# A change to a kernel

A Trainium2 kernel in Tile for eight cores. Each change is traced through the code before it is run; then its result is given, and at the end why.

## The inputs

From the reference program:

~~~python
kernel_name = 'mk_audio_tower_d1_tok_audfeat512_r4_d1231c'
~~~

The reference program's inputs, by name, type and shape, before any split over the cores:

~~~text
x: bfloat16 [32, 256, 128]
L0_tok_W: bfloat16 [640, 128]
L0_tok_b: bfloat16 [128]
L0_attn_w_qkv: bfloat16 [128, 384]
L0_attn_w_out: bfloat16 [128, 128]
L0_attn_b_out: bfloat16 [128]
L0_attn_gamma: bfloat16 [128]
L0_attn_beta: bfloat16 [128]
L0_ffn_Wr: bfloat16 [128, 8]
L0_ffn_br: bfloat16 [8]
L0_ffn_W1: bfloat16 [8, 128, 128]
L0_ffn_b1: bfloat16 [8, 128]
L0_ffn_W2: bfloat16 [8, 128, 128]
L0_ffn_b2: bfloat16 [8, 128]
~~~

## The kernel

This version passes the check below.

~~~python
import functools
import concourse.bass as bass
import concourse.tile as tile
from concourse import mybir
from concourse.libnrt import (
    PhysicalAddress,
    get_dma_mask_from_physical,
    logical_to_physical_core_id,
)
from concourse.masks import make_identity
BF = mybir.dt.bfloat16
F32 = mybir.dt.float32
ALU = mybir.AluOpType
ACTF = mybir.ActivationFunctionType
AX = mybir.AxisListType
EPS = 1e-5
NB = 4
E = 8
BIG = 1e30
WARM2 = 3
RMIN, RMAX = 1e-30, 1e25
ORDER = """
1P 2P 0P 0D 0P 0P 1D 1P 2D 2P 0D 0A 1D 1A 0D 0A 0A 2D 2A 3P 3D 3P 1D 1A 1A 0D 2D 1D 0P 0D 2A 3D 0A 3A 0D 1P 1D
1D 2A 0G 0P 0A 0D 0P 0A 0G 0A 0G 2D 2P 2D 1G 1P 1A 0P 1D 0A 0G 0A 1P 0G 0P 2D 2G 2P 3D 3A 3A 3D 3P 1A 0D 0D 1G
1A 2A 2D 0P 0A 1G 1P 3D 0P 1A 1G 1A 1G 3D 3G 3P 0D 0D 0D 0A 0A 0D 2P 2A 1P 2G 2A 2G 2P 2A 2G 1D 1D 1P 0P 0D 0P
1D 1P 1D 3A 3D 2A 2G 3P 3A 0D 1D 1D 1A 2P 3G 3A 3G 3P 0D 0D 2D 2D 2P 1A 1D 1P 3A 3G 2D 2P 1D 1P 2D 2D 3A 3G 1D
2D 2A 2A 1D 1D 1D 1D 1A 2D 3P 3D 3D 3D 3D 3D 1P 1A 2P 1P 2A 2P 1P 1A 2D 2D 2D 3P 3D 1P 2D 2D 2A 2P 2D 1A 1P 1A
1A 1D 2P 2P 2A 0D 0D 0A 3P 2P 2A 3D 3P 3D 3D 2P 2A 2A 2D 1P 3D 1D 0P 3A 3A 3D 2P 3P 0A 0P 3D 3P 3D 3D 3D 3D 0P
0A 0P 0A 3D 3A 3P 0P 0A 3D 3P 3P 3A 3P 3A 3P 3A 0D 0D 2D 0P 0D 3A 3D 3P 3D
"""
def input_shard_spec():
    return {"x": (("core_a", "core_b", "hbm"), None, None)}
def route(arm):
    rank = arm.logical % 8
    src = logical_to_physical_core_id(arm.logical, arm.node_id_4, trn_type="TRN2")
    dst = logical_to_physical_core_id(arm.logical - rank, arm.node_id_4, trn_type="TRN2")
    mask = get_dma_mask_from_physical(src, dst)
    return rank, PhysicalAddress.from_phys(dst), mask
def total_from(node_id):
    t = 0
    d = logical_to_physical_core_id(0, node_id, trn_type="TRN2")
    for r in range(1, 8):
        s = logical_to_physical_core_id(r, node_id, trn_type="TRN2")
        t += bin(get_dma_mask_from_physical(s, d)).count("1")
    return t
def kernel(tc, ins, outs):
    ins = {k: v[tuple(slice(None) for _ in v.shape)] for k, v in ins.items()}
    nc = tc.nc
    out = outs[0][:, :, :]
    from contextlib import ExitStack
    with ExitStack() as es:
        cp = es.enter_context(tc.sbuf_pool(name="const", bufs=1))
        wp = es.enter_context(tc.sbuf_pool(name="work", bufs=4))
        ps_sc = es.enter_context(tc.psum_pool(name="psc", bufs=2))
        ps_mm = es.enter_context(tc.psum_pool(name="pmm", bufs=4))
        def const(shape, dt, name):
            return cp.tile(shape, dt, name=name)
        xv = ins["x"].rearrange("b (p j) f -> b p j f", j=2)
        xl = []
        for b in range(NB):
            t = const([128, 2, 128], BF, f"xl{b}")
            xl.append(t)
        wsrc = const([128, 512], BF, "wsrc")
        nc.vector.memset(wsrc[:], 0.0)
        wps = ps_mm.tile([128, 512], F32, name="wps", tag="mm")
        for _ in range(6):
            nc.tensor.matmul(wps[:], lhsT=wsrc[:, 0:128], rhs=wsrc[:], start=True, stop=True)
        BR = const([128, 2, 128], BF, "BR")
        nc.vector.memset(BR[:], 0.0)
        E0 = const([128, 128], BF, "E0")
        nc.vector.memset(E0[:], 0.0)
        nc.vector.memset(E0[0:1, :], 1.0)
        ident = const([128, 128], BF, "ident")
        make_identity(nc, ident[:])
        Wt = const([128, 5, 128], BF, "Wt")
        wqkv = const([128, 384], BF, "wqkv")
        gb = const([128, 2], BF, "gb")
        wout = const([128, 128], BF, "wout")
        W1 = const([128, E, 128], BF, "W1")
        W2 = const([128, E, 128], BF, "W2")
        Wr = const([128, E], BF, "Wr")
        brr = const([128, E], BF, "brr")
        nc.vector.memset(brr[:], 0.0)
        b1r = const([E, E, 128], BF, "b1r")
        B2 = const([128, 128], BF, "B2")
        nc.sync.dma_start(out=Wt[:], in_=ins["L0_tok_W"].rearrange("(k f) u -> f k u", f=128))
        nc.scalar.dma_start(out=xl[0][:], in_=xv[0])
        nc.scalar.preload_act_table_set("natural_log_exp_and_others")
        nc.sync.dma_start(out=BR[0:1, 0, :], in_=ins["L0_tok_b"].unsqueeze(0))
        nc.sync.dma_start(out=xl[1][:], in_=xv[1])
        nc.sync.dma_start(out=gb[:, 0:1], in_=ins["L0_attn_gamma"].unsqueeze(1))
        nc.sync.dma_start(out=gb[:, 1:2], in_=ins["L0_attn_beta"].unsqueeze(1))
        nc.sync.dma_start(out=wqkv[:], in_=ins["L0_attn_w_qkv"][:, :])
        nc.sync.dma_start(out=xl[2][:], in_=xv[2])
        nc.sync.dma_start(out=wout[:], in_=ins["L0_attn_w_out"][:, :])
        nc.sync.dma_start(out=xl[3][:], in_=xv[3])
        nc.sync.dma_start(out=BR[0:1, 1, :], in_=ins["L0_attn_b_out"].unsqueeze(0))
        nc.sync.dma_start(out=W1[:], in_=ins["L0_ffn_W1"].rearrange("e h f -> h e f"))
        nc.sync.dma_start(out=Wr[:], in_=ins["L0_ffn_Wr"][:, :])
        nc.sync.dma_start(out=brr[0:1, :], in_=ins["L0_ffn_br"].unsqueeze(0))
        nc.sync.dma_start(
            out=b1r[:].rearrange("p e f -> p (e f)"),
            in_=ins["L0_ffn_b1"].rearrange("e f -> (e f)").partition_broadcast(E),
        )
        nc.sync.dma_start(out=W2[:], in_=ins["L0_ffn_W2"].rearrange("e f h -> f e h"))
        nc.gpsimd.memset(B2[:], 0.0)
        nc.sync.dma_start(out=B2[0:E, :], in_=ins["L0_ffn_b2"][:, :])
        epst = const([128, 2], F32, "epst")
        nc.vector.memset(epst[:, 0:1], EPS)
        nc.vector.memset(epst[:, 1:2], EPS * EPS)
        xT = []
        for b in range(NB):
            t = const([128, 2, 130], BF, f"xT{b}")
            nc.vector.memset(t[:, :, 128:130], 0.0)
            xT.append(t)
        Wqp = const([128, 2, 4, 2, 16], BF, "Wqp")
        nc.vector.memset(Wqp[:], 0.0)
        vaug = []
        for b in range(NB):
            t = const([128, 2, 8, 17], BF, f"vaug{b}")
            nc.gpsimd.memset(t[:], 1.0)
            vaug.append(t)
        gbf = const([128, 2], F32, "gbf")
        w8 = const([128, E], F32, "w8")
        LB = const([128, E, 128], BF, "LB")
        oh = [const([128, 2, 128], BF, f"oh{b}") for b in range(NB)]
        def prep_attn():
            wq = wqkv[:, 0:128].rearrange("d (r s i) -> d r s i", r=4, s=2)
            for par in range(2):
                nc.gpsimd.tensor_copy(Wqp[:, par, :, par, :], wq[:, :, par, :])
        def prep_ffn():
            for e in range(E):
                nc.gpsimd.memset(w8[:, e : e + 1], float(E - e))
            for b in range(NB):
                nc.gpsimd.memset(oh[b][:], 0.0)
            nc.gpsimd.memset(LB[:], 0.0)
            nc.gpsimd.affine_select(
                out=LB[0:E], in_=b1r[:], pattern=[[-1, E], [0, 128]],
                compare_op=ALU.is_equal, fill=-BIG, base=0, channel_multiplier=1,
            )
        rlall = const([128, NB, 2, 8], F32, "rlall")
        cmask = const([128, 128], F32, "cmask")
        qTs = [const([128, 2, 256], BF, f"qT{b}") for b in range(NB)]
        kTs = [const([128, 256], BF, f"kT{b}") for b in range(NB)]
        hs = [const([128, 2, 128], F32, f"hs{b}") for b in range(NB)]
        hx = [const([128, 2, 128], F32, f"hx{b}") for b in range(NB)]
        h2 = [const([128, 2, 128], F32, f"h2{b}") for b in range(NB)]
        ot = [const([128, 2, 128], BF, f"ot{b}") for b in range(NB)]
        xnT = [const([128, 256], BF, f"xnT{b}") for b in range(NB)]
        x2T = [const([128, 2, 128], BF, f"x2T{b}") for b in range(NB)]
        def S(eng, dur, acq=(), rel=(), name=None, dep=None):
            return (eng if isinstance(eng, tuple) else (eng,), dur, acq, rel, name, dep)
        def copy_on(e, o, i):
            if e == "A":
                nc.scalar.activation(o, i, ACTF.Identity)
            else:
                nc.vector.tensor_copy(o, i)
        def front(b):
            yield S("P", 0.14, ("mm",))
            tp = ps_mm.tile([128, 2, 128], BF, name="tp", tag="mm")
            for j in range(2):
                nc.tensor.transpose(tp[:, j, :], xl[b][:, j, :], ident[:])
            yield S("D", 0.2, (), ("mm",))
            nc.vector.tensor_copy(xT[b][:, :, 0:128], tp[:])
            if b == 0:
                yield S("P", 1.2, dep=())
                for _ in range(WARM2):
                    nc.tensor.matmul(wps[:], lhsT=wsrc[:, 0:128], rhs=wsrc[:], start=True, stop=True)
            yield S("P", 0.8, ("mm",))
            cv = ps_mm.tile([128, 2, 128], F32, name="cv", tag="mm")
            for j in range(2):
                for k in range(5):
                    par, off = (j + k) % 2, (j + k) // 2
                    nc.tensor.matmul(
                        cv[:, j, :], lhsT=xT[b][:, par, off : off + 128], rhs=Wt[:, k, :],
                        start=(k == 0), stop=False,
                    )
                nc.tensor.matmul(cv[:, j, :], lhsT=E0[:], rhs=BR[:, 0, :], start=False, stop=True)
            yield S("D", 0.4)
            st = wp.tile([128, 2, 6], F32, name="st", tag="st")
            mv = wp.tile([128, 2, 2], F32, name="mv", tag="mv")
            for j in range(2):
                nc.vector.bn_stats(st[:, j, :], cv[:, j, :])
            yield S("A", 0.27, (), ("mm",), name="hs")
            nc.scalar.activation(hs[b][:], cv[:], ACTF.Identity)
            yield S("D", 0.15)
            for j in range(2):
                nc.vector.bn_aggr(mv[:, j, :], st[:, j, :])
            yield S("A", 0.38)
            lnv = wp.tile([128, 2, 2], F32, name="lnv", tag="lnv")
            nc.scalar.activation(lnv[:, 0, :], mv[:, :, 1], ACTF.Ln, bias=epst[:, 0:1])
            nc.scalar.activation(lnv[:, 1, :], mv[:, :, 1], ACTF.Ln, bias=epst[:, 1:2], scale=1.0 + EPS)
            yield S("A", 0.1, name="rc")
            rc = wp.tile([128, 2, 2], F32, name="rc", tag="rc")
            nc.scalar.activation(rc[:], lnv[:], ACTF.Exp, scale=-0.5)
            yield S("D", 0.52, name="xn")
            xn = wp.tile([128, 2, 128], BF, name="xn", tag="xn")
            for j in range(2):
                nc.vector.tensor_scalar(
                    xn[:, j, :], hs[b][:, j, :], mv[:, j, 0:1], rc[:, 1, j : j + 1], ALU.subtract, ALU.mult
                )
            yield S("P", 0.14, ("mm",), name="tq")
            tq = ps_mm.tile([128, 2, 128], BF, name="tq", tag="mm")
            for j in range(2):
                nc.tensor.transpose(tq[:, j, :], xn[:, j, :], ident[:])
            if b == 0:
                yield S("D", 0.07, dep=("xn",))
                nc.vector.tensor_copy(gbf[:], gb[:])
            e = yield S(("D", "A"), 0.45, (), ("mm",), name="xnT", dep=("tq",))
            xo = xnT[b][:].rearrange("d (p j) -> d j p", j=2)
            if e == "A":
                nc.scalar.activation(xo, tq[:], ACTF.Identity, bias=gbf[:, 1:2], scale=gbf[:, 0:1])
            else:
                nc.vector.tensor_scalar(xo, tq[:], gbf[:, 0:1], gbf[:, 1:2], ALU.mult, ALU.add)
            yield S("D", 0.14, name="nm", dep=("rc",))
            nm = wp.tile([128, 2], F32, name="nm", tag="nm")
            nc.vector.scalar_tensor_tensor(nm[:], mv[:, :, 0], -1.0, rc[:, 0, :], ALU.mult, ALU.mult)
            s1 = wp.tile([128, 2], F32, name="s1", tag="s1")
            nc.vector.tensor_scalar(s1[:], rc[:, 0, :], 1.0, None, ALU.add)
            yield S("G", 0.84, dep=("nm",))
            for j in range(2):
                nc.gpsimd.tensor_scalar(
                    hx[b][:, j, :], hs[b][:, j, :], s1[:, j : j + 1], nm[:, j : j + 1], ALU.mult, ALU.add
                )
            yield S("P", 0.55, ("mm", "mm"), name="qkv", dep=("xnT",))
            kv = ps_mm.tile([128, 512], F32, name="kv", tag="mm")
            qp = ps_mm.tile([128, 512], F32, name="qp", tag="mm")
            nc.tensor.matmul(kv[:, 0:256], lhsT=wqkv[:, 128:256], rhs=xnT[b][:], start=True, stop=True)
            for s in range(2):
                nc.tensor.matmul(
                    kv[:, 256 + 128 * s : 384 + 128 * s], lhsT=xnT[b][:, 128 * s : 128 * s + 128],
                    rhs=wqkv[:, 256:384], start=True, stop=True,
                )
            for par in range(2):
                nc.tensor.matmul(
                    qp[:, 256 * par : 256 * par + 256],
                    lhsT=Wqp[:, par].rearrange("d r s i -> d (r s i)"), rhs=xnT[b][:],
                    start=True, stop=True,
                )
            yield S("A", 0.48, (), ("mm",), name="qT", dep=("qkv",))
            nc.scalar.activation(qTs[b][:].rearrange("d a t -> d (a t)"), qp[:], ACTF.Identity)
            yield S("D", 0.66, (), ("mm",), name="kT", dep=("qkv",))
            nc.vector.tensor_copy(kTs[b][:], kv[:, 0:256])
            nc.vector.tensor_copy(
                vaug[b][:, :, :, 0:16], kv[:, 256:512].rearrange("p (s h i) -> p s h i", s=2, h=8)
            )
        seen = []
        ones = const([128, 1], BF, "ones")
        nc.vector.memset(ones[:], 1.0)
        okmine = const([1, 8], F32, "okmine")
        okall = const([1, 8, 8], F32, "okall")
        def guard():
            rlf = rlall[:].rearrange("p b t h -> p (b t h)")
            yield S("D", 0.26)
            lim = wp.tile([128, 2], F32, name="lim", tag="lim")
            nc.vector.tensor_reduce(out=lim[:, 0:1], in_=rlf, axis=AX.X, op=ALU.min)
            nc.vector.tensor_reduce(out=lim[:, 1:2], in_=rlf, axis=AX.X, op=ALU.max)
            yield S("D", 0.14)
            okl = wp.tile([128, 2], F32, name="okl", tag="okl")
            nc.vector.tensor_scalar(okl[:, 0:1], lim[:, 0:1], RMIN, None, ALU.is_gt)
            nc.vector.tensor_scalar(okl[:, 1:2], lim[:, 1:2], RMAX, None, ALU.is_lt)
            yield S("D", 0.09)
            okb = wp.tile([128, 8], BF, name="okb", tag="okb")
            nc.vector.tensor_tensor(
                okb[:], okl[:, 0:1].to_broadcast([128, 8]), okl[:, 1:2].to_broadcast([128, 8]), ALU.mult
            )
            yield S("P", 0.1, ("mm",))
            pf = ps_mm.tile([1, 8], F32, name="pf", tag="mm")
            nc.tensor.matmul(pf[:], lhsT=ones[:], rhs=okb[:], start=True, stop=True)
            yield S("D", 0.1, (), ("mm",))
            nc.vector.tensor_copy(okmine[:], pf[:])
        def attn(b, safe=False):
            qT, kT, va = qTs[b], kTs[b], vaug[b]
            PT = wp.tile([128, 2, 4, 384], BF, name="PT", tag="PT")
            def probs(par, u, sc):
                nc.scalar.activation(PT[:, par, 2 * u : 2 * u + 2, :], sc[:, :, 0:384], ACTF.Exp, scale=0.25)
            def select(par, u):
                blk = PT[:, par, 2 * u : 2 * u + 2, :]
                diag = blk.rearrange("p h (a c) -> p h a c", a=3)[:, :, 0:3:2, :]
                nc.gpsimd.affine_select(
                    out=diag, in_=diag, pattern=[[0, 2], [0, 2], [1, 128]],
                    compare_op=ALU.is_ge, fill=0.0, base=0, channel_multiplier=-1,
                )
            for par in () if safe else range(2):
                yield S("P", 0.42, ("sc", "sc"), name=f"s{par}", dep=() if par == 0 else (f"e01",))
                sa = ps_sc.tile([128, 2, 512], F32, name="sa", tag="sc")
                sb = ps_sc.tile([128, 2, 512], F32, name="sb", tag="sc")
                dst = [sa[:, 0], sa[:, 1], sb[:, 0], sb[:, 1]]
                for r in range(4):
                    rows = slice(32 * r, 32 * r + 32)
                    nc.tensor.matmul(
                        dst[r][:, 0:256], lhsT=kT[rows, 0:128], rhs=qT[rows, par, :],
                        start=True, stop=True, tile_position=(32 * r, 0),
                    )
                for r in range(4):
                    rows = slice(32 * r, 32 * r + 32)
                    nc.tensor.matmul(
                        dst[r][:, 256:384], lhsT=kT[rows, 128:256], rhs=qT[rows, par, 128:256],
                        start=True, stop=True, tile_position=(32 * r, 0),
                    )
                for u in range(2):
                    yield S("A", 0.7, (), ("sc",), name=f"e{par}{u}", dep=(f"s{par}",))
                    probs(par, u, (sa, sb)[u])
                    yield S("G", 0.58, name=f"g{par}{u}", dep=(f"e{par}{u}",))
                    select(par, u)
            for par in range(2) if safe else ():
                for r in range(4):
                    rows = slice(32 * r, 32 * r + 32)
                    sn = ps_sc.tile([128, 2, 512], F32, name="sn", tag="sc")
                    nc.tensor.matmul(
                        sn[:, 0, 0:128], lhsT=qT[rows, par, 0:128], rhs=kT[rows, 0:128],
                        start=True, stop=True, tile_position=(32 * r, 0),
                    )
                    nc.tensor.matmul(
                        sn[:, 0, 128:384], lhsT=qT[rows, par, 128:256], rhs=kT[rows, 0:256],
                        start=True, stop=True, tile_position=(32 * r, 0),
                    )
                    sm = wp.tile([128, 384], F32, name="sm", tag="sm")
                    nc.vector.tensor_tensor(sm[:, 0:128], sn[:, 0, 0:128], cmask[:], ALU.add)
                    nc.vector.tensor_copy(sm[:, 128:256], sn[:, 0, 128:256])
                    nc.vector.tensor_tensor(sm[:, 256:384], sn[:, 0, 256:384], cmask[:], ALU.add)
                    mm = wp.tile([128, 2], F32, name="mm", tag="mmx")
                    nc.vector.reduce_max(out=mm[:, 0:1], in_=sm[:, 0:128], axis=AX.X)
                    nc.vector.reduce_max(out=mm[:, 1:2], in_=sm[:, 128:384], axis=AX.X)
                    nb = wp.tile([128, 2], F32, name="nb", tag="nbx")
                    nc.vector.tensor_scalar(nb[:], mm[:], -0.25, None, ALU.mult)
                    pn = wp.tile([128, 384], BF, name="pn", tag="pn")
                    nc.scalar.activation(pn[:, 0:128], sm[:, 0:128], ACTF.Exp, scale=0.25, bias=nb[:, 0:1])
                    nc.scalar.activation(pn[:, 128:384], sm[:, 128:384], ACTF.Exp, scale=0.25, bias=nb[:, 1:2])
                    tn = ps_mm.tile([128, 3, 128], BF, name="tn", tag="mm")
                    for i in range(3):
                        nc.tensor.transpose(tn[:, i, :], pn[:, 128 * i : 128 * i + 128], ident[:])
                    nc.vector.tensor_copy(PT[:, par, r, :], tn[:].rearrange("p i s -> p (i s)"))
            yield S("P", 0.68, ("mm",), dep=("g11",))
            O = ps_mm.tile([128, 2, 8, 17], F32, name="O", tag="mm")
            for par in range(2):
                for r in range(4):
                    h = 2 * r + par
                    P = PT[:, par, r, :]
                    nc.tensor.matmul(O[:, 0, h, :], lhsT=P[:, 0:128], rhs=va[:, 0, h, :], start=True, stop=True)
                    nc.tensor.matmul(O[:, 1, h, :], lhsT=P[:, 128:256], rhs=va[:, 0, h, :], start=True, stop=False)
                    nc.tensor.matmul(O[:, 1, h, :], lhsT=P[:, 256:384], rhs=va[:, 1, h, :], start=False, stop=True)
            yield S("D", 0.17)
            rl = rlall[:, b]
            nc.vector.reciprocal(rl, O[:, :, :, 16])
            yield S("D", 0.33, (), ("mm",), name="On")
            On = wp.tile([128, 2, 8, 16], BF, name="On", tag="On")
            nc.vector.tensor_tensor(
                On[:], O[:, :, :, 0:16], rl.unsqueeze(3).to_broadcast([128, 2, 8, 16]), ALU.mult
            )
            seen.append(b)
            if len(seen) == NB:
                yield from guard()
            yield S("P", 0.14, ("mm",), dep=None if safe else ("On",))
            to = ps_mm.tile([128, 256], BF, name="to", tag="mm")
            for s in range(2):
                nc.tensor.transpose(to[:, 128 * s : 128 * s + 128], On[:, s].rearrange("p h i -> p (h i)"), ident[:])
            e = yield S(("D", "A"), (0.2, 0.265), (), ("mm",))
            OT = wp.tile([128, 256], BF, name="OT", tag="OT")
            copy_on(e, OT[:], to[:])
            yield S("P", 0.28, ("mm",))
            pj = ps_mm.tile([128, 2, 128], F32, name="pj", tag="mm")
            OTv = OT[:].rearrange("d (p j) -> d j p", j=2)
            for j in range(2):
                nc.tensor.matmul(pj[:, j, :], lhsT=OTv[:, j, :], rhs=wout[:], start=True, stop=False)
                nc.tensor.matmul(pj[:, j, :], lhsT=E0[:], rhs=BR[:, 1, :], start=False, stop=True)
            yield S("D", 0.33, (), ("mm",))
            nc.vector.tensor_tensor(h2[b][:], pj[:], hx[b][:], ALU.add)
            yield S("D", 0.4)
            st = wp.tile([128, 2, 6], F32, name="st2", tag="st2")
            mv = wp.tile([128, 2, 2], F32, name="mv2", tag="mv2")
            for j in range(2):
                nc.vector.bn_stats(st[:, j, :], h2[b][:, j, :])
            yield S("D", 0.15)
            for j in range(2):
                nc.vector.bn_aggr(mv[:, j, :], st[:, j, :])
            yield S("A", 0.19)
            lnv = wp.tile([128, 2], F32, name="lnv2", tag="lnv2")
            nc.scalar.activation(lnv[:], mv[:, :, 1], ACTF.Ln, bias=epst[:, 0:1])
            yield S("A", 0.1)
            rc = wp.tile([128, 2], F32, name="rc2", tag="rc2")
            nc.scalar.activation(rc[:], lnv[:], ACTF.Exp, scale=-0.5)
            yield S("D", 0.52)
            x2 = wp.tile([128, 2, 128], BF, name="x2", tag="x2")
            for j in range(2):
                nc.vector.tensor_scalar(
                    x2[:, j, :], h2[b][:, j, :], mv[:, j, 0:1], rc[:, j : j + 1], ALU.subtract, ALU.mult
                )
            yield S("P", 0.14, ("mm",))
            tx = ps_mm.tile([128, 2, 128], BF, name="tx", tag="mm")
            for j in range(2):
                nc.tensor.transpose(tx[:, j, :], x2[:, j, :], ident[:])
            e = yield S(("D", "A"), (0.2, 0.265), (), ("mm",))
            copy_on(e, x2T[b][:], tx[:])
            yield from ffn(b)
        def ffn(b):
            xt = x2T[b]
            yield S("P", 0.12, ("mm",))
            lg = ps_mm.tile([128, 2, E], F32, name="lg", tag="mm")
            for i in range(2):
                nc.tensor.matmul(lg[:, i, :], lhsT=xt[:, i, :], rhs=Wr[:], start=True, stop=False)
                nc.tensor.matmul(lg[:, i, :], lhsT=E0[:], rhs=brr[:], start=False, stop=True)
            yield S("D", 0.08, name="mx")
            mx = wp.tile([128, 2], F32, name="mx", tag="mx")
            nc.vector.reduce_max(out=mx[:], in_=lg[:], axis=AX.X)
            yield S("D", 0.28, name="sq")
            sq = wp.tile([128, 2, E], F32, name="sq", tag="sq")
            for i in range(2):
                nc.vector.scalar_tensor_tensor(
                    sq[:, i, :], lg[:, i, :], mx[:, i : i + 1], w8[:], ALU.is_ge, ALU.mult
                )
            yield S("D", 0.09, (), ("mm",), name="d")
            d = wp.tile([128, 2, E], F32, name="d", tag="d")
            nc.vector.tensor_tensor(d[:], lg[:], mx[:].unsqueeze(2).to_broadcast([128, 2, E]), ALU.subtract)
            yield S("D", 0.09, dep=("sq",))
            ms = wp.tile([128, 2], F32, name="ms", tag="ms")
            nc.vector.reduce_max(out=ms[:], in_=sq[:], axis=AX.X)
            yield S("D", 0.09, name="oh")
            nc.vector.tensor_tensor(
                oh[b][:, :, 0:E], sq[:], ms[:].unsqueeze(2).to_broadcast([128, 2, E]), ALU.is_equal
            )
            yield S("A", 0.1, dep=("d",), name="ex")
            ex = wp.tile([128, 2, E], F32, name="ex", tag="ex")
            nc.scalar.activation(ex[:], d[:], ACTF.Exp)
            yield S("P", 0.14, ("mm",), dep=("oh",))
            tm = ps_mm.tile([128, 2, 128], BF, name="tm", tag="mm")
            for i in range(2):
                nc.tensor.transpose(tm[:, i, :], oh[b][:, i, :], ident[:])
            e = yield S(("D", "A"), (0.2, 0.265), (), ("mm",), name="M")
            M = wp.tile([128, 2, 128], BF, name="M", tag="M")
            copy_on(e, M[:], tm[:])
            h1s, hps = [], []
            def up(ep):
                hp = ps_mm.tile([128, 2, 256], F32, name="hp", tag="mm")
                for u in range(2):
                    e = 2 * ep + u
                    nc.tensor.matmul(hp[:, u, :], lhsT=W1[:, e, :], rhs=xt[:], start=True, stop=False)
                    nc.tensor.matmul(hp[:, u, :], lhsT=LB[:, e, :], rhs=M[:], start=False, stop=True)
                hps.append(hp)
            yield S("P", 0.54, ("mm",), name="u0")
            up(0)
            for ep in range(4):
                if ep < 3:
                    yield S("P", 0.54, ("mm",), name=f"u{ep + 1}", dep=(f"u{ep}",))
                    up(ep + 1)
                e = yield S(("A", "D"), (0.48, 0.6), (), ("mm",), dep=(f"u{ep}",), name=f"r{ep}")
                h1 = wp.tile([128, 2, 256], BF, name="h1", tag=f"h1{ep}")
                if e == "A":
                    nc.scalar.activation(h1[:], hps[ep][:], ACTF.Relu)
                else:
                    nc.vector.tensor_scalar(h1[:], hps[ep][:], 0.0, None, ALU.max)
                h1s.append(h1)
            yield S("D", 0.18, dep=("ex",))
            se = wp.tile([128, 2], F32, name="se", tag="se")
            nc.vector.reduce_sum(out=se[:], in_=ex[:], axis=AX.X)
            G = wp.tile([128, 2], F32, name="G", tag="G")
            nc.vector.reciprocal(G[:], se[:])
            yield S("P", 1.2, ("mm",), dep=("r2", "r3"))
            y = ps_mm.tile([128, 2, 128], F32, name="y", tag="mm")
            for i in range(2):
                nc.tensor.matmul(y[:, i, :], lhsT=M[:, i, :], rhs=B2[:], start=True, stop=False)
                for e in range(E):
                    nc.tensor.matmul(
                        y[:, i, :], lhsT=h1s[e // 2][:, e % 2, 128 * i : 128 * i + 128], rhs=W2[:, e, :],
                        start=False, stop=(e == E - 1),
                    )
            yield S("D", 0.52, (), ("mm",))
            for j in range(2):
                nc.vector.scalar_tensor_tensor(
                    ot[b][:, j, :], y[:, j, :], G[:, j : j + 1], h2[b][:, j, :], ALU.mult, ALU.add
                )
        def batch(b):
            yield from front(b)
            yield from attn(b)
        def keep_warm(n):
            wt = ps_mm.tile([128, 512], F32, name="wt", tag="mm")
            for _ in range(n):
                nc.tensor.matmul(wt[:], lhsT=wsrc[:, 0:128], rhs=wsrc[:], start=True, stop=True)
        def follow(chains, order):
            live = [[g, next(g)] for g in chains]
            for w in order.split():
                if w[0] == "w":
                    keep_warm(int(w[1:]))
                    continue
                c = live[int(w[0])]
                assert w[1] in c[1][0], (w, c[1])
                try:
                    c[1] = c[0].send(w[1])
                except StopIteration:
                    c[1] = None
            assert all(c[1] is None for c in live)
        prep_attn()
        prep_ffn()
        engines = {
            mybir.EngineType.PE, mybir.EngineType.Activation, mybir.EngineType.DVE, mybir.EngineType.Pool,
        }
        with tc.manual_schedule(engines=engines):
            follow([batch(b) for b in range(NB)], ORDER)
        rv = [const([128, 7, 256], BF, f"rv{b}") for b in range(NB)]
        ov = out.rearrange("(r b) (p j) f -> b p r (j f)", b=NB, j=2)
        same = all(
            logical_to_physical_core_id(lg, 0, trn_type="TRN2") == logical_to_physical_core_id(lg, 1, trn_type="TRN2")
            for lg in range(128)
        )
        n = 128 if same else 512
        with tc.collective(
            replica_groups=[list(range(8))], shared_outs=[t[:] for t in rv] + [okall[:]], sems=NB + 1
        ) as cc:
            inc = cc.remote_dma_broadcast_einops(
                okall[:], okmine[:], remote_sem=cc.sems[NB], repeat="R p f -> S p R f"
            )
            cc.wait_inc(cc.sems[NB], inc, acquire=[okall[:]])
            for arm in tc.SwitchCoreId([mybir.EngineType.Pool, mybir.EngineType.SP], n=n):
                rank, pa, mask = route(arm)
                if rank != 0:
                    for b in range(NB):
                        cc.remote_dma(
                            rv[b][:, rank - 1, :], ot[b][:].rearrange("p j f -> p (j f)"),
                            remote_sem=cc.sems[b], pid=pa.pnc, routing_id=pa.rid, dma_engine_mask=mask,
                        )
                else:
                    for b in range(NB):
                        nc.sync.dma_start(out=ov[b, :, 0, :], in_=ot[b][0:126].rearrange("p j f -> p (j f)"))
                        cc.wait_inc(cc.sems[b], total_from(arm.node_id_4), acquire=[rv[b][:]])
                        nc.sync.dma_start(out=ov[b, :, 1:8, :], in_=rv[b][0:126])
        oksum = const([1, 1], F32, "oksum")
        nc.vector.reduce_sum(out=oksum[:], in_=okall[:].rearrange("p r f -> p (r f)"), axis=AX.X)
        badi = const([1, 1], mybir.dt.int32, "badi")
        nc.vector.tensor_scalar(badi[:], oksum[:], 8 * 8 * 128 - 0.5, None, ALU.is_lt)
        bad = nc.values_load(badi[:], min_val=0, max_val=1)
        with tc.If(bad > 0):
            nc.gpsimd.memset(cmask[:], 0.0)
            nc.gpsimd.affine_select(
                out=cmask[:], in_=cmask[:], pattern=[[-1, 128]], compare_op=ALU.is_ge,
                fill=-BIG, base=0, channel_multiplier=1,
            )
            for b in range(NB):
                g = attn(b, safe=True)
                st_ = next(g)
                while True:
                    try:
                        st_ = g.send(st_[0][0])
                    except StopIteration:
                        break
            oall = const([128, NB, 256], BF, "oall")
            for b in range(NB):
                nc.vector.tensor_copy(oall[:, b], ot[b][:].rearrange("p j f -> p (j f)"))
            gall = const([128, 8, NB * 256], BF, "gall")
            with tc.collective(replica_groups=[list(range(8))], shared_outs=[gall[:]], sems=1) as c2:
                inc2 = c2.remote_dma_broadcast_einops(
                    gall[:], oall[:].rearrange("p b f -> p (b f)"), remote_sem=c2.sems[0], repeat="R p f -> S p R f"
                )
                c2.wait_inc(c2.sems[0], inc2, acquire=[gall[:]])
            for b in range(NB):
                nc.sync.dma_start(out=ov[b], in_=gall[0:126, :, 256 * b : 256 * b + 256])
~~~

## The check

Each version is built for the chip and then run in the instruction-level simulator with its race detector on. The run must end, and the outputs must be finite and agree with the reference within bounds. A version can fail by a data race, a semaphore race, a deadlock, NaN or inf, wrong values, a read of memory that it has not written, or a refusal by the build. The simulator fills memory that was never written with NaN and refuses most reads of bytes that still belong to an earlier tile. Tile gives a tile its slot at its first write; tiles of one tag take their slots in the order in which the code first writes them, while other ready work may be reordered; a deadlock over slots is found when the kernel is built. The race detector takes semaphore waits and drains, with what follows from them, as order. Queue order serves between TensorE's matmuls and transposes, except in the row-tile case below; on another engine it does not order a compute instruction's write after an earlier compute instruction's read, whatever the distance. It also counts as data races, when nothing orders them, two engines on one PSUM bank and 32-partition quadrant, reads included; two matmuls from different row tiles of one tiling mode into one bank and quadrant; and two Pool instructions in which different Q7 cores both read or both write the same 16 partitions, the cores being counted from each operand's start partition. A wait on an engine's compute instruction covers its earlier compute instructions. Most reads of SBUF or PSUM bytes last written under another tensor's name are refused, padding included.

## Change 1, to the kernel above

~~~diff
--- before.py
+++ after.py
@@ -20,13 +20,13 @@
 WARM2 = 3
 RMIN, RMAX = 1e-30, 1e25
 ORDER = """
-1P 2P 0P 0D 0P 0P 1D 1P 2D 2P 0D 0A 1D 1A 0D 0A 0A 2D 2A 3P 3D 3P 1D 1A 1A 0D 2D 1D 0P 0D 2A 3D 0A 3A 0D 1P 1D
-1D 2A 0G 0P 0A 0D 0P 0A 0G 0A 0G 2D 2P 2D 1G 1P 1A 0P 1D 0A 0G 0A 1P 0G 0P 2D 2G 2P 3D 3A 3A 3D 3P 1A 0D 0D 1G
-1A 2A 2D 0P 0A 1G 1P 3D 0P 1A 1G 1A 1G 3D 3G 3P 0D 0D 0D 0A 0A 0D 2P 2A 1P 2G 2A 2G 2P 2A 2G 1D 1D 1P 0P 0D 0P
-1D 1P 1D 3A 3D 2A 2G 3P 3A 0D 1D 1D 1A 2P 3G 3A 3G 3P 0D 0D 2D 2D 2P 1A 1D 1P 3A 3G 2D 2P 1D 1P 2D 2D 3A 3G 1D
-2D 2A 2A 1D 1D 1D 1D 1A 2D 3P 3D 3D 3D 3D 3D 1P 1A 2P 1P 2A 2P 1P 1A 2D 2D 2D 3P 3D 1P 2D 2D 2A 2P 2D 1A 1P 1A
-1A 1D 2P 2P 2A 0D 0D 0A 3P 2P 2A 3D 3P 3D 3D 2P 2A 2A 2D 1P 3D 1D 0P 3A 3A 3D 2P 3P 0A 0P 3D 3P 3D 3D 3D 3D 0P
-0A 0P 0A 3D 3A 3P 0P 0A 3D 3P 3P 3A 3P 3A 3P 3A 0D 0D 2D 0P 0D 3A 3D 3P 3D
+2P 0P 0D 0P 2D 0P 0D 0D 0D 0A 0A 0D 3P 1P 2P 2D 0P 0A 0D 2D 2D 2A 2A 0G 0P 0A 3D 3P 3D 3D 2G 3D 0A 0A 0P 0A 0G
+0A 0G 2P 2D 2D 2G 2P 2A 0P 0A 0G 0A 0G 1D 1P 2D 2D w3 2P 3A 3A w1 0P 1D 1D 1D 1A 1A 1D w1 1P 3G 3P 0D 0D 2A 2G
+2A 0P 0D 3A 1A 1D 2G 2P 3D 3G 3P 2A 2G 2A 3D 3A 0P 0D 3A w4 3P 3A 2G 2P 0D 0D 0A 1G 1P 2D 2D 0A 0D 3G 3A 2P 2A
+0P 1D 3G 3P 1A 1D 2P 2D 0A 0P 0D 3A 3G 2D 2D 3A w4 1P 2A 2A 0D 0D 0D 0D 0A 0P 0D 3G 3P 3D 3D 0P 2G 1A 1G 1A 1G
+1P 1A 1G 3P 2P 3D 3P 2D 2P 1A 1G 0P 0D 0P 0A 0P 2D 2D 2D 2D 2D 2A 2P 3D 3D 3D 0A 3A 2D 1P 1D 1D 1D 1D 1D 2P 2P
+3A 3G 3P 3D 3P 3D 3D 3D 0A 2A 2P 2A 1P 1D 1P 1D 1P 3D 3D 3A 3P 3D 2P 2A 2A 1D 1D 1D 1A 1A 1D 0D 0P 0D 3P 3P 3A
+1P 1A 2D 3P 1P 1D 1D 2P 3A 1D 1D 1D 1A 1P 1A 2D 3P 1P 1P 1A 1P 1A 3D 3D 3D 3P 3D 1P 1A 1A 1D w3 1P 1D
 """
 def input_shard_spec():
     return {"x": (("core_a", "core_b", "hbm"), None, None)}
@@ -125,6 +125,7 @@
         LB = const([128, E, 128], BF, "LB")
         oh = [const([128, 2, 128], BF, f"oh{b}") for b in range(NB)]
         def prep_attn():
+            nc.gpsimd.tensor_copy(gbf[:], gb[:])
             wq = wqkv[:, 0:128].rearrange("d (r s i) -> d r s i", r=4, s=2)
             for par in range(2):
                 nc.gpsimd.tensor_copy(Wqp[:, par, :, par, :], wq[:, :, par, :])
@@ -181,8 +182,8 @@
             mv = wp.tile([128, 2, 2], F32, name="mv", tag="mv")
             for j in range(2):
                 nc.vector.bn_stats(st[:, j, :], cv[:, j, :])
-            yield S("A", 0.27, (), ("mm",), name="hs")
-            nc.scalar.activation(hs[b][:], cv[:], ACTF.Identity)
+            e = yield S(("A", "D"), (0.27, 0.33), (), ("mm",), name="hs")
+            copy_on(e, hs[b][:], cv[:])
             yield S("D", 0.15)
             for j in range(2):
                 nc.vector.bn_aggr(mv[:, j, :], st[:, j, :])
@@ -193,19 +194,16 @@
             yield S("A", 0.1, name="rc")
             rc = wp.tile([128, 2, 2], F32, name="rc", tag="rc")
             nc.scalar.activation(rc[:], lnv[:], ACTF.Exp, scale=-0.5)
-            yield S("D", 0.52, name="xn")
+            e = yield S(("D", "G"), (0.52, 0.86), name="xn")
             xn = wp.tile([128, 2, 128], BF, name="xn", tag="xn")
             for j in range(2):
-                nc.vector.tensor_scalar(
+                (nc.gpsimd if e == "G" else nc.vector).tensor_scalar(
                     xn[:, j, :], hs[b][:, j, :], mv[:, j, 0:1], rc[:, 1, j : j + 1], ALU.subtract, ALU.mult
                 )
             yield S("P", 0.14, ("mm",), name="tq")
             tq = ps_mm.tile([128, 2, 128], BF, name="tq", tag="mm")
             for j in range(2):
                 nc.tensor.transpose(tq[:, j, :], xn[:, j, :], ident[:])
-            if b == 0:
-                yield S("D", 0.07, dep=("xn",))
-                nc.vector.tensor_copy(gbf[:], gb[:])
             e = yield S(("D", "A"), 0.45, (), ("mm",), name="xnT", dep=("tq",))
             xo = xnT[b][:].rearrange("d (p j) -> d j p", j=2)
             if e == "A":
@@ -237,13 +235,12 @@
                     lhsT=Wqp[:, par].rearrange("d r s i -> d (r s i)"), rhs=xnT[b][:],
                     start=True, stop=True,
                 )
-            yield S("A", 0.48, (), ("mm",), name="qT", dep=("qkv",))
-            nc.scalar.activation(qTs[b][:].rearrange("d a t -> d (a t)"), qp[:], ACTF.Identity)
-            yield S("D", 0.66, (), ("mm",), name="kT", dep=("qkv",))
-            nc.vector.tensor_copy(kTs[b][:], kv[:, 0:256])
-            nc.vector.tensor_copy(
-                vaug[b][:, :, :, 0:16], kv[:, 256:512].rearrange("p (s h i) -> p s h i", s=2, h=8)
-            )
+            e = yield S(("A", "D"), (0.48, 0.6), (), ("mm",), name="qT", dep=("qkv",))
+            copy_on(e, qTs[b][:].rearrange("d a t -> d (a t)"), qp[:])
+            e = yield S(("D", "A"), (0.33, 0.265), name="kT", dep=("qkv",))
+            copy_on(e, kTs[b][:], kv[:, 0:256])
+            e = yield S(("D", "A"), (0.33, 0.265), (), ("mm",), name="va", dep=("kT",))
+            copy_on(e, vaug[b][:, :, :, 0:16], kv[:, 256:512].rearrange("p (s h i) -> p s h i", s=2, h=8))
         seen = []
         ones = const([128, 1], BF, "ones")
         nc.vector.memset(ones[:], 1.0)
@@ -282,7 +279,7 @@
                     compare_op=ALU.is_ge, fill=0.0, base=0, channel_multiplier=-1,
                 )
             for par in () if safe else range(2):
-                yield S("P", 0.42, ("sc", "sc"), name=f"s{par}", dep=() if par == 0 else (f"e01",))
+                yield S("P", 0.42, ("sc", "sc"), name=f"s{par}", dep=("qT", "kT") if par == 0 else (f"e01",))
                 sa = ps_sc.tile([128, 2, 512], F32, name="sa", tag="sc")
                 sb = ps_sc.tile([128, 2, 512], F32, name="sb", tag="sc")
                 dst = [sa[:, 0], sa[:, 1], sb[:, 0], sb[:, 1]]
@@ -331,7 +328,7 @@
                     for i in range(3):
                         nc.tensor.transpose(tn[:, i, :], pn[:, 128 * i : 128 * i + 128], ident[:])
                     nc.vector.tensor_copy(PT[:, par, r, :], tn[:].rearrange("p i s -> p (i s)"))
-            yield S("P", 0.68, ("mm",), dep=("g11",))
+            yield S("P", 0.68, ("mm",), dep=("g11", "va"))
             O = ps_mm.tile([128, 2, 8, 17], F32, name="O", tag="mm")
             for par in range(2):
                 for r in range(4):
@@ -380,10 +377,10 @@
             yield S("A", 0.1)
             rc = wp.tile([128, 2], F32, name="rc2", tag="rc2")
             nc.scalar.activation(rc[:], lnv[:], ACTF.Exp, scale=-0.5)
-            yield S("D", 0.52)
+            e = yield S(("D", "G"), (0.52, 0.86))
             x2 = wp.tile([128, 2, 128], BF, name="x2", tag="x2")
             for j in range(2):
-                nc.vector.tensor_scalar(
+                (nc.gpsimd if e == "G" else nc.vector).tensor_scalar(
                     x2[:, j, :], h2[b][:, j, :], mv[:, j, 0:1], rc[:, j : j + 1], ALU.subtract, ALU.mult
                 )
             yield S("P", 0.14, ("mm",))
@@ -464,7 +461,7 @@
                         y[:, i, :], lhsT=h1s[e // 2][:, e % 2, 128 * i : 128 * i + 128], rhs=W2[:, e, :],
                         start=False, stop=(e == E - 1),
                     )
-            yield S("D", 0.52, (), ("mm",))
+            yield S("D", 0.53, (), ("mm",))
             for j in range(2):
                 nc.vector.scalar_tensor_tensor(
                     ot[b][:, j, :], y[:, j, :], G[:, j : j + 1], h2[b][:, j, :], ALU.mult, ALU.add
@@ -476,6 +473,7 @@
             wt = ps_mm.tile([128, 512], F32, name="wt", tag="mm")
             for _ in range(n):
                 nc.tensor.matmul(wt[:], lhsT=wsrc[:, 0:128], rhs=wsrc[:], start=True, stop=True)
+        done = []
         def follow(chains, order):
             live = [[g, next(g)] for g in chains]
             for w in order.split():
@@ -488,6 +486,7 @@
                     c[1] = c[0].send(w[1])
                 except StopIteration:
                     c[1] = None
+                    done.append(int(w[0]))
             assert all(c[1] is None for c in live)
         prep_attn()
         prep_ffn()
@@ -513,13 +512,13 @@
             for arm in tc.SwitchCoreId([mybir.EngineType.Pool, mybir.EngineType.SP], n=n):
                 rank, pa, mask = route(arm)
                 if rank != 0:
-                    for b in range(NB):
+                    for b in done:
                         cc.remote_dma(
                             rv[b][:, rank - 1, :], ot[b][:].rearrange("p j f -> p (j f)"),
                             remote_sem=cc.sems[b], pid=pa.pnc, routing_id=pa.rid, dma_engine_mask=mask,
                         )
                 else:
-                    for b in range(NB):
+                    for b in done:
                         nc.sync.dma_start(out=ov[b, :, 0, :], in_=ot[b][0:126].rearrange("p j f -> p (j f)"))
                         cc.wait_inc(cc.sems[b], total_from(arm.node_id_4), acquire=[rv[b][:]])
                         nc.sync.dma_start(out=ov[b, :, 1:8, :], in_=rv[b][0:126])
~~~

### Trace

1. Hunks in diff order.
   - `ORDER`: new tokens, including `w3 w1 w1 w4 w4 w3`; sets engine order, and so slots of tags `mm` (4 banks) and `sc` (2 slots of 2 banks).
   - `prep_attn`: `gbf` written on Pool from `gb`; the DVE copy in `front(0)` is removed.
   - `hs`: ScalarE or DVE copies `cv`.
   - `xn`, `x2`: DVE or Pool.
   - `qT`, `kT`, `va`: selectable engine; `va` split from `kT`, and releases `kv`.
   - `dep=` and durations: annotations.
   - `done`: filled as chains end; orders the remote sends and the root's waits.

2. Yields per chain under the new code. Front: P tp, D, (b=0: P warm), P cv, D stats, A/D hs, D, A, A, D/G xn, P tq, D/A xnT, D nm, G hx, P kv+qp, A/D qT, D/A kT, D/A va. Attention: P, A, G, A, G, P, A, G, A, G, P O, D, D, (guard D D D P D for the fourth chain), P to, D/A, P pj, D, D, D, A, A, D/G x2, P tx, D/A. FFN: P lg, D×5, A, P tm, D/A, P u0, P u1, r0, P u2, r1, P u3, r2, r3, D, P y, D.
   `follow` asserts `w[1] in c[1][0]`, so one misfit token would stop the build.

3. First row of tokens with live `mm` tiles; `wps` holds one until the warm matmuls. `2P`: wps, tp2. `0P`: 3. `0D`: 2. `0P` (warm): wps is finished, 1. `2D`: 0. `0P` cv0: 1. `0D 0D 0D`: stats, hs on DVE (0 live), aggregate. `0A 0A 0D`: Ln, Exp, xn on DVE. `3P 1P 2P`: tp3, tp1, cv2, 3 live. `2D`. `0P` tq0: 4. `0A`: 3. `0D` nm. `2D 2D 2A 2A`: cv2 freed, 2 live. `0G` hx. `0P` kv0, qp0: 4. `0A` qT: 3. `3D`: 2. `3P` cv3, `3D 3D`: back to 2. `2G` is xn on Pool. `3D`. `0A 0A`: kT and va, 1 live (tp1). `0P` takes both `sc` slots. No removed-yield mismatch: chain 0 has no D token where the old `gbf` copy stood.

4. Row 2: tq2 in and out, kv2+qp2 gives 3, qT gives 2, `1D` frees tp1, `1P` cv1 gives 2, `2D 2D` kT and va leave 1. `w3` takes a second slot that needs no reader. O0 makes 2; cv1 freed by `1D 1D`; second `w1` has 1 live beside it; tq1 and tq3 make 3; O0 freed leaves 2.
   Row 3: to0 in and out, `3A 1A` both xnT, 0 live. kv3+qp3: 2; `3D` qT, then `3A` kT; pj0 in and out; `3A` va: 0 at `w4`. O2, kv1+qp1: 3; O2 freed, to2 in and out: 2.
   Row 4: tx0 makes 3; `1D` qT, `1A` kT, `1D` va leave 1; pj2 in and out; tx0 freed; lg0 makes 1 at the second `w4`. tm0 and O3 come and go; u0 of chain 0 remains.

5. Row 5 is the tight part. to3, tx2: 3; to3 freed, pj3: 3; tx2 freed, lg2: 3; u1 of chain 0: 4; r0 on DVE: 3; u2: 4; r1: 3; u3: 4; `2D 2D 2D` frees lg2: 3; tm2: 4; pj3 freed: 3; r2: 2; tm2 freed: 1. `1P` O1, then `1D`×5: reciprocal, On, and three guard steps, since chains 0, 2, 3 have already appended to `seen`. u0, u1 of chain 2: 3.
   Row 6: tx3 makes 4, freed; lg3 makes 4, freed by the third `3D`; `0A` r3 and `2A` r0: 1. u2 and r1 of chain 2; `1P 1D` is guard's pf and `okmine`; to1, pj1, tm3 and u3 stay at 3 or less. `0D 0P 0D` ends chain 0. u0, u1 of chain 3, then r0: 1.
   Row 7: tx1 in and out, u2 of chain 3, lg1, y2: 4; r1 of chain 3: 3; lg1 freed: 2; tm1 in and out; y2 freed, chain 2 ends: 1. u3 of chain 3, u0 and u1 of chain 1: 4; r0: 3; u2: 4; r1: 3; `3D 3D`: 1; y3 ends chain 3. u3, r2, r3, then `w3` with 0 live, y1, end. Every token fits, and `done` is [0, 2, 3, 1].

6. Can slots deadlock? Every acquisition finds at most 4 live tiles including itself, and every release lies earlier in traced order, so a free-pool allocation has a consistent order. For `sc`, chain 0's second pair ends before chain 2's first, chain 2's before chain 3's, chain 3's before chain 1's, and within a chain both `e0u` precede the second pair. Work-pool tags are used at most once per chain in the scheduled part, at most four uses of four buffers.

7. Does a `w` tile race in PSUM? `wt` is written with full-array matmuls from `wsrc`, written by memset. Earlier users of its slot have released it. Its next user writes from TensorE too, where program order holds, and row-tiled scores live only in `sc`. Bits left set by `wt` are harmless: each later group begins with `start=True`.

8. Chain 1 runs kT on ScalarE and va on DVE, both reading bank `kv`. Is that a bank collision? The Trainium skill's PSUM page counts read against read as one. Both read the same tile, and Tile serializes two engines on one bank within a tensor, so the second waits. `kv` is released only after both accessors. Chain 3's `qp` on DVE and `kv` on ScalarE are distinct tiles, hence distinct banks. `hs` on DVE only removes a cross-engine pair on `cv`.

9. Are the Pool operands legal? xn reads `hs`, `mv`, `rc`; x2 reads `h2`, `mv2`, `rc2`; all are SBUF, while Pool's ban is on PSUM. The scalars are [128,1] fp32, and output is a bf16 SBUF tile. All start at partition 0, so each Q7 core keeps its own 16 partitions, and the two `j` instructions write disjoint columns. Writers ScalarE and DVE, and reader TensorE, are cross-engine dependencies which Tile tracks.

10. `gbf` is read by the first xnT. `nc.gpsimd.tensor_copy(gbf[:], gb[:])` is traced before `follow`, after both `gb` DMAs covered both columns, so the bytes are written under the name `gbf` and a semaphore joins Pool to ScalarE and DVE. `vaug` keeps column 16 from its memset; ScalarE writing columns 0 to 15 in bf16 is an SBUF write with matching [128,2,8,16] shapes.

11. The collective: every arm iterates the complete list [0, 2, 3, 1], each b once. Senders increment `cc.sems[b]` for the same b that the root waits on with `total_from`; no send waits for one of the root's `cc.wait_inc` calls, so the order of `done` cannot form a cycle. `rv[b]` and row `rank - 1` are unchanged. Each send depends on the last write of `ot[b]`.

12. The safe path sends `st_[0][0]`, giving "D" for x2 and A or D elsewhere; `seen` grows to 5 and beyond, so guard is not re-entered. Arithmetic stays in fp32, so no value shift beyond rounding is expected.

13. Nothing fails in the steps above. The riskiest new access is chain 1's `kv` read by two engines, closed by Tile's ordering of `copy_on(e, kTs[b][:], kv[:, 0:256])` before the `vaug` copy on the same tile. Slot pressure reaches exactly 4 but never 5. The forecast is a pass.

Verdict before the run: it passes the check (chance of passing: 90 in 100).

### Result

The version passed the check.

## Why change 1 passed

A near version read memory that it had not written, or went out of bounds:

~~~text
concourse.bass_interp.WorkerFailure: Worker process crashed during simulation: 1 (exit code 1), 2 (exit code 1), 3 (exit code 1), 4 (exit code 1), 5 (exit code 1), 6 (exit code 1), 8 (exit code 1)
Worker 1 raised RuntimeError: Attempt to read data for sbuf tensor gbf_180 (id: 34) accessed memory that's uninitialized
(The other workers' errors are in this exception's `raised`, and on stderr.)
~~~

From that version to this one (the hunks that bear on the fault; 11 others are left out):

~~~diff
--- before.py
+++ after.py
@@ -21,11 +21,11 @@
 RMIN, RMAX = 1e-30, 1e25
 ORDER = """
-0P 1P 2P 0D 0P 1D 2D 1P 0P 2P 1D 1A 1D 1A 0D 1A 3P 2D 1D 2A 1P 3D 0A 0D 0A 1D 3P 1D 1G 1P 0A 2D 0D 2A 1A 1D 1P
-0P 1A 0D 0D 1G 1A 0D 3D 0G 0P 3A 0A 0D 0P 0A 1G 3D 0G 0A w4 1P 2A 0G 2D 3A w1 2P 3A 2D 1A 1G 2D 1A 1G w4 0P 0A
-3D w1 1P 0G 0A 1D 1D 2G 2P 2A 2D 2P 1P 2A 1D 1P 0G 2G 2A 1D 0P 1D 2G 2P 1D 2A 0D 0D 3P 3D 1A 2G 2A w2 0P 0D 3D
-w2 0P 1A 3G 3P 1D 2G 3A 3D 3P 1P 1A 2P 0D 3A 0D 1P 2D 1D 2D 3G 3A 1D w3 2P 0D 3G 1D 3P 1D 1D 0A 2D 1A 0A 1P 3A
-2P 0D 1D w1 0P 3G 3A 1P 2D 0D 0P 2D 1P 1A 0D 3G 2D 3P 0D 2A 0D 0D 0D 0A 0P 3D 3D 2A 1P 1A 0A 3D 1P 1A 3D 3D 3P
-1A 3D 3P 3D 0P 1D 3P 0P 2D 0A 3D 0P 0A 3D 3D 1P 3A 3A 3D 0P 0A 1D 3P 2P 3D 0A 3P 0D 0P 3D 3D 2A 3D 3D 2P 3D 3A
-2D 3P 2D 3A 2D 2D 2D 2A 3P 2P 3P 3A 2D 2P 0D 3P 3A 3P 3A 3A 3D 2P 2D 2P 2A 2P 2A 2A 2D 3P 2P 3D 2D
+2P 0P 0D 0P 2D 0P 0D 0D 0D 0A 0A 0D 3P 1P 2P 2D 0P 0A 0D 2D 2D 2A 2A 0G 0P 0A 3D 3P 3D 3D 2G 3D 0A 0A 0P 0A 0G
+0A 0G 2P 2D 2D 2G 2P 2A 0P 0A 0G 0A 0G 1D 1P 2D 2D w3 2P 3A 3A w1 0P 1D 1D 1D 1A 1A 1D w1 1P 3G 3P 0D 0D 2A 2G
+2A 0P 0D 3A 1A 1D 2G 2P 3D 3G 3P 2A 2G 2A 3D 3A 0P 0D 3A w4 3P 3A 2G 2P 0D 0D 0A 1G 1P 2D 2D 0A 0D 3G 3A 2P 2A
+0P 1D 3G 3P 1A 1D 2P 2D 0A 0P 0D 3A 3G 2D 2D 3A w4 1P 2A 2A 0D 0D 0D 0D 0A 0P 0D 3G 3P 3D 3D 0P 2G 1A 1G 1A 1G
+1P 1A 1G 3P 2P 3D 3P 2D 2P 1A 1G 0P 0D 0P 0A 0P 2D 2D 2D 2D 2D 2A 2P 3D 3D 3D 0A 3A 2D 1P 1D 1D 1D 1D 1D 2P 2P
+3A 3G 3P 3D 3P 3D 3D 3D 0A 2A 2P 2A 1P 1D 1P 1D 1P 3D 3D 3A 3P 3D 2P 2A 2A 1D 1D 1D 1A 1A 1D 0D 0P 0D 3P 3P 3A
+1P 1A 2D 3P 1P 1D 1D 2P 3A 1D 1D 1D 1A 1P 1A 2D 3P 1P 1P 1A 1P 1A 3D 3D 3D 3P 3D 1P 1A 1A 1D w3 1P 1D
 """
 def input_shard_spec():
@@ -126,4 +126,5 @@
         oh = [const([128, 2, 128], BF, f"oh{b}") for b in range(NB)]
         def prep_attn():
+            nc.gpsimd.tensor_copy(gbf[:], gb[:])
             wq = wqkv[:, 0:128].rearrange("d (r s i) -> d r s i", r=4, s=2)
             for par in range(2):
@@ -204,7 +205,4 @@
             for j in range(2):
                 nc.tensor.transpose(tq[:, j, :], xn[:, j, :], ident[:])
-            if b == 0:
-                yield S("D", 0.07, dep=("xn",))
-                nc.vector.tensor_copy(gbf[:], gb[:])
             e = yield S(("D", "A"), 0.45, (), ("mm",), name="xnT", dep=("tq",))
             xo = xnT[b][:].rearrange("d (p j) -> d j p", j=2)
~~~

The easiest place to break is `gbf`, read by every chain's `xnT` step. `nc.gpsimd.tensor_copy(gbf[:], gb[:])` now stands in `prep_attn`, called before `follow`, so the write is traced ahead of all four chains whatever `ORDER` says, and Tile can add the wait from Pool to ScalarE or DVE.

The near version kept `nc.vector.tensor_copy(gbf[:], gb[:])` under `if b == 0`, inside `front(0)`. Its `ORDER` lets chain 1 lead. Chain 1 reaches `1P` for `tq` and then `1D` for `xnT`, while chain 0 has got no further than its two `Ln` activations; its `rc`, `xn`, `tq` and `gbf` tokens all come later. So `xnT` of chain 1 is traced before any write of `gbf`, and the message names just that: "sbuf tensor gbf_180" uninitialized. The message does not name the reading instruction, but `gbf` is read only in the `xnT` steps, and chain 1's is the only one that this `ORDER` puts before the copy.

The kernel before the change had the same conditional copy and was protected only by its `ORDER`, in which chain 0's copy precedes the first `xnT` of another chain. The rule, that unwritten memory may as a rule not be read, comes from the check and the message. Slots hold as well: `mm` peaks at its 4 buffers.

The trace in hindsight. The forecast was right. Step 10 decided it: it names the writer of `gbf`, its place before `follow`, and the DMAs of both columns before it. The recount agrees with steps 3 to 5: `mm` reaches 4 and never 5, and chains end as [0, 2, 3, 1]. Step 13 ranked the shared `kv` bank as the riskiest access; the near version shows that `gbf` was a live risk, which step 10 had already closed. The build settles the slot question of step 6; the pass settles the `kv` question of step 8 for the check, but not for the chip, which was not run.

To carry over. When a hand-written order of interleaved chains changes, find each shared tile that only one chain writes and check that its write is traced before the first read by any other chain. Moving the write ahead of all chains removes that dependence on the order.
